# A change to a kernel

A Trainium2 kernel in raw Bass. Each change is traced through the code before it is run; then its result is given, and at the end why.

## The inputs

From the reference program:

~~~python
kernel_name = 'mk_sandwich_d1_jaxref_r4_c9ff54'
~~~

The reference program's inputs, by name, type and shape:

~~~text
L0_attn_x: float32 [8, 512, 256]
L0_attn_in_proj_w: float32 [512, 256]
L0_attn_conv_w: float32 [512, 4]
L0_attn_x_proj_w: float32 [33, 512]
L0_attn_dt_proj_w: float32 [512, 1]
L0_attn_dt_proj_b: float32 [512]
L0_attn_A_log: float32 [512, 16]
L0_attn_D: float32 [512]
L0_attn_out_proj_w: float32 [256, 512]
L0_attn_norm_w: float32 [256]
L0_attn_norm_b: float32 [256]
L0_ffn_gate_w: float32 [256, 8]
L0_ffn_sh_gate: float32 [256, 512]
L0_ffn_sh_up: float32 [256, 512]
L0_ffn_sh_down: float32 [512, 256]
L0_ffn_rt_gate: float32 [8, 256, 512]
L0_ffn_rt_up: float32 [8, 256, 512]
L0_ffn_rt_down: float32 [8, 512, 256]
~~~

## The kernel

This version passes the check below. Parts that the changes do not touch are left out, as marked.

~~~python
from contextlib import ExitStack
import numpy as np
import concourse.bass as bass
from concourse import mybir
from concourse.alu_op_type import AluOpType as ALU
F32 = mybir.dt.float32
BF16 = mybir.dt.bfloat16
I32 = mybir.dt.int32
U32 = mybir.dt.uint32
ACT = mybir.ActivationFunctionType
AX = mybir.AxisListType
P = 128
EPS = 1e-5
HALF_ROOT = float(np.sqrt(0.5))
LN_MARGIN = 2e-9
def build(nc, x, winT, conv_w, xprojT, dt_w, dt_b, A_log, D, woutT, norm_w, norm_b,
          gate_w, sh_gate, sh_up, sh_down, rt_gate, rt_up, rt_down, out):
    NB, L, DIM = x.shape
    DIN = winT.shape[1]
    N = A_log.shape[1]
    TAPS = conv_w.shape[1]
    KC = DIM // P
    C = DIN // P
    J = L // P
    NT = NB * J
    TOK = NB * L
    E, _, FF = rt_gate.shape
# ... lines 28 to 34 stand in the diff
    xn_d = nc.dram_tensor("xn_rows", (TOK, DIM), F32).ap()
    xnT_d = nc.dram_tensor("xn_columns", (NB, P, KC * L), F32).ap()
    xs_d = nc.dram_tensor("slot_in", (SLOT_TILES * P, DIM), F32).ap()
    y_d = nc.dram_tensor("slot_out", (SLOT_TILES * P, DIM), F32).ap()
    ctx = ExitStack()
    with ctx:
        def sb(name, shape, dt=F32, where=ctx):
            return where.enter_context(nc.sbuf_tensor(name, shape, dt))
        def sem(name):
            return ctx.enter_context(nc.semaphore(name))
# ... lines 45 to 50 stand in the diff
        mone = sb("mone", [P, 1])
        zrow = sb("zrow", [P, DIM])
        carrier = sb("carrier", [P, 1])
        A = ExitStack()
        ctx.enter_context(A)
        win = sb("win", [P, KC, DIN], where=A)
        cw = sb("cw", [P, C, TAPS], where=A)
        xp = sb("xp", [P, C, 1 + G3], where=A)
        w_dt = sb("w_dt", [P, C, P], where=A)
        w_bc = sb("w_bc", [P, C, 4, G3], where=A)
        dtw = sb("dtw", [P, C], where=A)
        dtb = sb("dtb", [P, C], where=A)
        alog = sb("alog", [P, C, N], where=A)
        aneg = sb("aneg", [P, C, N], where=A)
        dcol = sb("dcol", [P, C], where=A)
        wout = sb("wout", [P, C, DIM], where=A)
        nw = sb("nw", [P, KC], where=A)
        nb_ = sb("nb", [P, KC], where=A)
# ... lines 69 to 90 stand in the diff
        xnTb = sb("xnTb", [P, KC, L], where=A)
        bst = [sb(f"bst{i}", [P, J, 6], where=A) for i in range(4)]
        mv = [sb(f"mv{i}", [P, J, 2], where=A) for i in range(4)]
        lnv = [sb(f"lnv{i}", [P, J], where=A) for i in range(4)]
        rstd = [sb(f"rstd{i}", [P, J], where=A) for i in range(4)]
        nmr = [sb(f"nmr{i}", [P, J], where=A) for i in range(4)]
# ... lines 97 to 100 left out
        wg = sb("wg", [P, E, KC, FF], where=WG)
        WG.close()
        HALF = NT // 2
        fx1 = sb("fx1", [P, HALF, DIM], where=M)
        sb("wg_rest", [P, E * KC * FF - HALF * DIM], where=M)
        wu = sb("wu", [P, E, KC, FF], where=M)
        wd = sb("wd", [P, E, FC, DIM], where=M)
        SH = ExitStack()
        ctx.enter_context(SH)
        shg = sb("shg", [P, KC, FF], where=SH)
        shu = sb("shu", [P, KC, FF], where=SH)
        shd = sb("shd", [P, FC, DIM], where=SH)
        xg = [sb("xg0", [P, KC, L], where=SH)]
        SH.close()
        fx0 = sb("fx0", [P, HALF, DIM], where=M)
        ysh = sb("ysh", [P, NT, DIM], where=M)
        sg = [sb(f"sg{i}", [P, FF], where=M) for i in range(2)]
        xg.append(sb("xg1", [P, KC, L], where=M))
        xsl = [sb(f"xsl{i}", [P, DIM], where=M) for i in range(2)]
        xsT = [sb(f"xsT{i}", [P, KC, P], where=M) for i in range(2)]
        MS = ExitStack()
        ctx.enter_context(MS)
        actS = [sb(f"actS{i}", [P, FC, L], where=MS) for i in range(2)]
# ... lines 124 to 149 left out
        xrow = [sb(f"xrow{i}", [P, J, DIM], where=R) for i in range(2)]
# ... lines 151 to 159 left out
        aexp = sem("aexp")
        zeroed = sem("zeroed")
        x_loaded = sem("x_loaded")
# ... lines 163 to 169 stand in the diff
        weighted = sem("weighted")
        summed = sem("summed")
        vf = sem("vector_front_chain")
        vb = sem("vector_back_chain")
        sf = sem("scalar_chain")
# ... lines 175 to 183 left out
        xh_ready = sem("xh_ready")
        dtin_ready = sem("dtin_ready")
        proj_ready = sem("proj_ready")
        z_done = sem("z_done")
        sq_ready = sem("sq_ready")
        soft_ready = sem("soft_ready")
# ... lines 190 to 196 stand in the diff
        x1_normed = sem("x1_normed")
        x1_ready = sem("x1_ready")
        xn_ready = sem("xn_ready")
# ... lines 200 to 205 left out
        xnT_kept = sem("xnT_kept")
# ... lines 207 to 257 left out
        def _(sp):
# ... lines 259 to 274 left out
            sp.dma_start(xs_d.rearrange("(t p) c -> p t c", p=P),
                         zrow[:].unsqueeze(1).broadcast_to([P, SLOT_TILES, DIM])).then_inc(slots_zeroed, 16)
# ... lines 277 to 312 left out
            for b in range(2, NB):
                sp.wait_ge(scattered[b % 2], 16 * J * (b // 2))
# ... lines 315 to 321 left out
            def load_residual(dst, h):
                for g in range(NB // 2):
                    rows = slice((h * NB // 2 + g) * J, (h * NB // 2 + g + 1) * J)
                    sp.dma_start(dst[:, g * J:(g + 1) * J, :], x1t_v[:, rows, :]).then_inc(f_loaded[h], 16)
            sp.wait_ge(s_down, 2 * NB)
            load_residual(fx0, 0)
            with sp.Fori(0, SLOT_TILES - 4, 2) as s:
# ... lines 329 to 341 left out
            for h, src in enumerate((fx0, fx1)):
                with sp.Fori(h * NQ // 2, (h + 1) * NQ // 2 - 1, 2) as q:
# ... lines 344 to 348 left out
        def _(pool):
            nc.gpsimd.memset(zrow[:], 0.0).then_inc(zeroed, 1)
            nc.gpsimd.memset(ident[:], 0.0).then_inc(ident_made, 1)
# ... lines 352 to 384 stand in the diff
            pool.wait_ge(xn_stored, 16 * NB)
            nc.gpsimd.iota(iotaEi[:], pattern=[[1, E]], base=-E, channel_multiplier=0)
            nc.gpsimd.iota(iotaJi[:], pattern=[[1, SLOT_TILES]], base=0, channel_multiplier=0)
# ... lines 388 to 396 left out
            for b in range(NB):
                pool.wait_ge(xrow_loaded[b % 2], 16 * (b // 2 + 1))
                nc.gpsimd.tensor_tensor(xrow[b % 2][:], xrow[b % 2][:],
                                        score[:, b * J:(b + 1) * J].unsqueeze(2).broadcast_to([P, J, DIM]),
                                        ALU.mult).then_inc(xrow_scaled, 1)
                pool.wait_ge(xrow_scaled, b + 1)
                for j in range(J):
                    t = b * J + j
# ... lines 405 to 418 left out
        def _(act):
# ... lines 420 to 423 left out
            nc.scalar.activation(alog[:], alog[:], ACT.Exp).then_inc(aexp, 1)
            act.wait_ge(setup, 1)
            def inv_std(i, b):
                act.wait_ge(mv_ready[i], b + 1)
                nc.scalar.activation(lnv[i][:], mv[i][:, :, 1], ACT.Ln, bias=epsc[:]).then_inc(rs_ready[i], 1)
                act.wait_ge(rs_ready[i], 2 * b + 1)
                nc.scalar.activation(rstd[i][:], lnv[i][:], ACT.Exp, scale=-0.5).then_inc(rs_ready[i], 1)
            def normed(i, b, dst, src):
                act.wait_ge(mv_ready[i], b + 1)
                nc.scalar.activation(lnv[i][:], mv[i][:, :, 1], ACT.Ln, bias=epsc[:])
                nc.scalar.activation(nmr[i][:], mv[i][:, :, 0], ACT.Identity, scale=-1.0).then_inc(rs_ready[i], 1)
                act.wait_ge(rs_ready[i], 3 * b + 1)
                nc.scalar.activation(rstd[i][:], lnv[i][:], ACT.Exp, scale=-0.5).then_inc(rs_ready[i], 1)
                act.wait_ge(rs_ready[i], 3 * b + 2)
                for j in range(J):
                    last = nc.scalar.activation(nmr[i][:, j:j + 1], nmr[i][:, j:j + 1], ACT.Identity,
                                                scale=rstd[i][:, j:j + 1])
                last.then_inc(rs_ready[i], 1)
                act.wait_ge(rs_ready[i], 3 * b + 3)
                for j in range(J):
# ... lines 444 to 458 stand in the diff
                            act.wait_ge(inproj_ready, C * f)
# ... lines 460 to 480 stand in the diff
                        last = nc.scalar.activation(acc[:, c], psF[:], ACT.Identity,
                                                    scale=dtw[:, c:c + 1], bias=dtb[:, c:c + 1])
# ... lines 483 to 560 stand in the diff
                u = g * FC + c
                act.wait_ge(s_up, u + 1)
                if not (isinstance(u, int) and u < 2):
                    act.wait_ge(s_act, u - 1)
                nc.scalar.activation(sg[c % 2][:], psY[:, c % 2], ACT.Silu).then_inc(s_silu, 1)
            def sh_keep(g):
                for h in range(2):
                    act.wait_ge(s_down, 2 * g + h + 1)
                    nc.scalar.activation(ysh[:, bass.ds(g * J + 2 * h, 2), :].rearrange("p a c -> p (a c)"),
                                         (psF, psG)[h][:], ACT.Identity).then_inc(s_kept, 1)
# ... lines 571 to 581 left out
            with act.Fori(2, NB - 3, 2) as g:
# ... lines 583 to 592 left out
            def rt_silu(s, i):
# ... lines 594 to 596 left out
                nc.scalar.activation(sg[i][:], psY[:, i], ACT.Silu).then_inc(r_silu, 1)
            def rt_out(s, i):
# ... lines 599 to 601 left out
                nc.scalar.activation(yo[i][:], (psF, psG)[i][:, 0:DIM], ACT.Identity).then_inc(yo_ready, 1)
# ... lines 603 to 610 left out
            with act.Fori(2, SLOT_TILES - 2, 2) as s:
# ... lines 612 to 620 left out
            def fin(q, i):
                act.wait_ge(f_mv, q + 1)
                nc.scalar.activation(fln[i][:], fmv[i][:, :, 1], ACT.Ln, bias=epsc[:])
                nc.scalar.activation(fnm[i][:], fmv[i][:, :, 0], ACT.Identity, scale=-1.0).then_inc(f_rs, 1)
                act.wait_ge(f_rs, 3 * q + 1)
                nc.scalar.activation(frs[i][:], fln[i][:], ACT.Exp, scale=-0.5).then_inc(f_rs, 1)
                act.wait_ge(f_rs, 3 * q + 2)
                for h in range(2):
                    last = nc.scalar.activation(fnm[i][:, h:h + 1], fnm[i][:, h:h + 1], ACT.Identity,
                                                scale=frs[i][:, h:h + 1])
                last.then_inc(f_rs, 1)
                act.wait_ge(f_rs, 3 * q + 3)
                for h in range(2):
                    last = nc.scalar.activation(fy[i][:, h, :], fy[i][:, h, :], ACT.Identity,
                                                scale=frs[i][:, h:h + 1], bias=fnm[i][:, h:h + 1])
                last.then_inc(f_normed, 1)
            with act.Fori(0, NT // 2 - FRING + 1, FRING) as q:
                for i in range(FRING):
                    fin(q + i, i)
        VF_PER = 10
        VB_PER = 2
        @block.vector
# ... lines 643 to 649 stand in the diff
            for g in range(4):
                nc.vector.tensor_copy(w_bc[:, :, g, :], xp[:, :, 1:1 + G3])
            dve.wait_ge(ident_made, 2)
            nc.vector.tensor_tensor(sel_f[:], ident[:, 0:G3], ident[:, 64:64 + G3], ALU.add).then_inc(vf, 1)
            dve.wait_ge(vf, 1)
            nc.vector.tensor_tensor(sel[:], sel_f[:], ident[:, 96:96 + G3], ALU.add)
            dve.wait_ge(aexp, 1)
            nc.vector.tensor_scalar(aneg[:], alog[:], -1.0, None, ALU.mult).then_inc(setup, 1)
            VF0 = 1
            class Chain:
                def __init__(self, s, per, base):
                    self.s, self.per, self.base, self.n = s, per, base, 0
                def link(self, b, ins):
                    self.n += 1
                    ins.then_inc(self.s, 1)
                    dve.wait_ge(self.s, b * self.per + self.base + (self.n - 1) % self.per + 1)
            cf = Chain(vf, VF_PER, VF0)
            cb = Chain(vb, VB_PER, 0)
            def stats(i, chain, b, src):
                for j in range(J):
                    last = nc.vector.bn_stats(out=bst[i][:, j, :], in_=src[:, j, :])
                chain.link(b, last)
                nc.vector.memset(carrier[:], 0.0)
                for j in range(J):
                    last = nc.vector.bn_aggr(out=mv[i][:, j, :], in_=bst[i][:, j, :])
                last.then_inc(mv_ready[i], 1)
            def normed(i, b, dst, src):
                dve.wait_ge(rs_ready[i], 2 * (b + 1))
                dve.wait_ge(mv_ready[i], b + 1)
                for j in range(J):
                    last = nc.vector.tensor_scalar(dst[:, j, :], src[:, j, :], mv[i][:, j, 0:1],
                                                   rstd[i][:, j:j + 1], ALU.subtract, ALU.mult)
                return last
            def front(f, par, slot_):
                first = isinstance(f, int) and f == 0
                if slot_ == 1:
                    dve.wait_ge(x_loaded, 16 * (f + 1))
                    stats(0, cf, f, xin)
                if slot_ == 3:
# ... lines 689 to 696 stand in the diff
                            last = nc.vector.scalar_tensor_tensor(
                                out=acc[:, c, s:L], in0=sq[:, c, 0:L - s],
                                scalar=cw[:, c, TAPS - 1 - s:TAPS - s], in1=acc[:, c, s:L],
                                op0=ALU.mult, op1=ALU.add)
                            if s == TAPS - 1:
# ... lines 702 to 708 stand in the diff
                    cf.link(f, last)
                    nc.vector.tensor_copy(parts[par][64:P], rest[64:P]).then_inc(parts_ready, 1)
# ... lines 711 to 733 stand in the diff
                                                       (psF, psG)[h][:],
                                                       h0[par][:, 2 * h:2 * h + 2].rearrange("p a c -> p (a c)"),
                                                       ALU.add)
# ... lines 737 to 750 stand in the diff
            def beside(i, par, do_front, do_back, d):
                if do_back:
                    back(i - 1, 1 - par, d)
# ... lines 754 to 787 stand in the diff
                ins.then_inc(rc, 1)
                dve.wait_ge(rc, rn[0])
            def bt(a):
                return a.unsqueeze(2).broadcast_to([P, NT, E])
            def be(a):
                return a.unsqueeze(1).broadcast_to([P, NT, E])
# ... lines 794 to 797 left out
            link(nc.vector.tensor_copy(iotaE[:], iotaEi[:]))
            nc.vector.tensor_reduce(out=mx[:], in_=logits[:], axis=AX.X, op=ALU.max).then_inc(mx_ready, 1)
            dve.wait_ge(mx_ready, 1)
            link(nc.vector.tensor_tensor(q[:], logits[:], bt(mx[:]), ALU.is_equal))
            link(nc.vector.tensor_tensor(q[:], q[:], be(iotaE[:]), ALU.mult))
            link(nc.vector.tensor_reduce(out=mn[:], in_=q[:], axis=AX.X, op=ALU.min))
            nc.vector.tensor_tensor(oh[:], be(iotaE[:]), bt(mn[:]), ALU.is_equal).then_inc(oh_ready, 1)
            def sh_act(g, gp, c):
                u = g * FC + c
                dve.wait_ge(s_silu, u + 1)
                if c == 0 and not (isinstance(g, int) and g < 2):
                    dve.wait_ge(s_down, 2 * (g - 1))
                nc.vector.tensor_tensor(actS[gp][:, c], sg[c % 2][:], psY[:, 2 + c % 2], ALU.mult).then_inc(s_act, 1)
# ... lines 811 to 813 left out
            link(nc.vector.tensor_copy(cnt[:].rearrange("p t e -> p (t e)"), psC[:, 0:NT * E]))
            for e in range(E):
                last = nc.vector.tensor_tensor_scan(incl[:, :, e], onesT[:], cnt[:, :, e], 0.0, ALU.mult, ALU.add)
            link(last)
            link(nc.vector.tensor_tensor(q[:].rearrange("p t e -> p (t e)"), psB[:, 0:NT * E],
                                         incl[:].rearrange("p t e -> p (t e)"), ALU.add))
            link(nc.vector.tensor_tensor(q[:], q[:], cnt[:], ALU.subtract))
            link(nc.vector.tensor_scalar(ti[:], incl[:, NT - 1, :], float(P - 1), None, ALU.add))
# ... lines 822 to 840 left out
            def copy_xsT(s, i):
# ... lines 842 to 844 left out
                nc.vector.tensor_copy(xsT[i][:].rearrange("p k t -> p (k t)"), psB[:, 0:KC * P]).then_inc(xsT_copied, 1)
            def rt_act(s, i):
# ... lines 847 to 849 left out
                nc.vector.tensor_tensor(actN[i][:], sg[i][:], psY[:, 2 + i], ALU.mult).then_inc(r_act, 1)
            def copy_actT(s, i):
# ... lines 852 to 854 left out
                nc.vector.tensor_copy(actT[i][:].rearrange("p k t -> p (k t)"), psC[:]).then_inc(actT_copied, 1)
# ... lines 856 to 875 left out
            def fin_sum(q, i):
                dve.wait_ge(gathered[i], (32 // FRING) * (q - i) + 32)
                nc.vector.tensor_tensor(fy[i][:], fy[i][:], ysh[:, bass.ds(2 * q, 2), :], ALU.add).then_inc(f_chain, 1)
# ... lines 879 to 887 left out
            def fin_out(q, i, dst, first):
                dve.wait_ge(f_normed, q + 1)
                pair = dst[:, bass.ds(2 * (q - first), 2), :]
                nc.vector.tensor_tensor(pair, fy[i][:], pair, ALU.add).then_inc(f_ready, 1)
# ... lines 892 to 903 left out
        def _(pe):
# ... lines 905 to 907 left out
            def bcast_row(dst, par, r):
                return nc.tensor.matmul(dst[:], sel[:, r:r + 1].broadcast_to([P, P]), parts[par][:],
# ... lines 910 to 916 stand in the diff
                        pe.wait_ge(parts_ready, 2 * f)
                    if not (isinstance(f, int) and f < 2):
                        pe.wait_ge(ao_done, f - 1)
                    for k in range(KC):
                        for j in range(J):
# ... lines 922 to 959 stand in the diff
                    else:
                        pe.wait_ge(z_done, fronts + 1)
                        pe.wait_ge(parts_ready, 2 * (fronts + 1))
                    for k in range(KC):
                        for j in range(J):
# ... lines 965 to 1014 stand in the diff
                    pe.wait_ge(xg_loaded[i], 8 * (g - i) + 16)
                if not (isinstance(u, int) and u < 2):
                    pe.wait_ge(s_act, u - 1)
                for w, bank in ((shg, psY[:, c % 2]), (shu, psY[:, 2 + c % 2])):
                    for k in range(KC):
# ... lines 1020 to 1026 stand in the diff
            pe.wait_ge(oh_ready, 1)
            oh = rt["oh"][:].rearrange("p t e -> p (t e)")
            nc.tensor.matmul(psB[:, 0:NT * E], upper[:], oh, start=True, stop=True).then_inc(rank_ready, 1)
            nc.tensor.matmul(psC[:, 0:NT * E], ones[:], oh, start=True, stop=True).then_inc(rank_ready, 1)
            def sh_down_(g, gp):
                pe.wait_ge(s_act, (g + 1) * FC)
                for j in range(J):
                    if j % 2 == 0 and not (isinstance(g, int) and g == 0):
                        pe.wait_ge(s_kept, 2 * g + j // 2 - 1)
                    for c in range(FC):
                        last = nc.tensor.matmul((psF, psG)[j // 2][:, (j % 2) * DIM:(j % 2 + 1) * DIM],
# ... lines 1038 to 1044 left out
            with pe.Fori(2, NB - 1, 2) as g:
# ... lines 1046 to 1050 left out
            def xsT_(s, i):
                pe.wait_ge(xsl_loaded[i], 8 * (s - i) + 16)
                if not (isinstance(s, int) and s == 0):
                    pe.wait_ge(xsT_copied, s)
                for k in range(KC):
                    last = nc.tensor.transpose(psB[:, k * P:(k + 1) * P], xsl[i][:, k * P:(k + 1) * P], ident[:])
# ... lines 1057 to 1144 left out
~~~

## The check

Each version is built for the chip and then run in the instruction-level simulator with its race detector on. The run must end, and the outputs must be finite and agree with the reference within bounds. A version can fail by a data race, a semaphore race, a deadlock, NaN or inf, wrong values, a read of memory that it has not written, or a refusal by the build. The simulator fills memory that was never written with NaN and refuses most reads of bytes that still belong to an earlier tile.

## Change 1, to the kernel above

~~~diff
--- before.py
+++ after.py
@@ -28,7 +28,14 @@
     FC = FF // P
     SLOT_TILES = (TOK + E * (P - 1)) // P
     CL = C * L
-    RING = 4
+    H = 2
+    CH = C // H
+    Q = H * N
+    RD = 4
+    RS = 8
+    SUM_LAG = 3
+    AHEAD = 3
+    C_FROM = 21
     FRING = 8
     G3 = 2 * N
     x1_d = nc.dram_tensor("x1_rows", (TOK, DIM), F32).ap()
@@ -45,6 +52,7 @@
         ps = [ctx.enter_context(nc.psum_tensor(f"bank{i}", [P, 512], F32)) for i in range(4, 8)]
         psY = ctx.enter_context(nc.psum_tensor("psY", [P, C, L], F32))
         psB, psC, psF, psG = ps
+        psX = psY[:, CH:C]
         ident = sb("ident", [P, P])
         logits = sb("logits", [P, NT, E])
         epsc = sb("epsc", [P, 1])
@@ -69,22 +77,23 @@
         gw = sb("gw", [P, KC, E], where=A)
         sel_f = sb("sel_f", [P, G3], where=A)
         sel = sb("sel", [P, G3], BF16, where=A)
-        decay = [sb(f"decay{i}", [P, C, L], where=A) for i in range(RING)]
-        st = [sb(f"state{i}", [P, C, L], where=A) for i in range(RING)]
+        decay = [sb(f"decay{i}", [P, CH, L], where=A) for i in range(RD)]
+        st = [sb(f"state{i}", [P, CH, L], where=A) for i in range(RS)]
         dt = [sb(f"dt{i}", [P, C, L], where=A) for i in range(2)]
         xh = [sb(f"xh{i}", [P, C, L], where=A) for i in range(2)]
         acc = sb("acc", [P, C, L], where=A)
         tmp = sb("tmp", [P, C, L], where=A)
         yv = sb("yv", [P, C, L], where=A)
         sq = sb("sq", [P, C, L], where=A)
-        bbc = [sb(f"bbc{i}", [P, L], where=A) for i in range(RING)]
+        cbc = sb("cbc", [P, N, L], where=A)
         parts = [sb(f"parts{i}", [P, L], BF16, where=A) for i in range(2)]
         rest = sb("rest", [P, L], where=A)
         xin = sb("xin", [P, J, DIM], where=A)
         xres = sb("xres", [P, J, DIM], where=A)
         h0 = [sb(f"h0_{i}", [P, J, DIM], where=A) for i in range(2)]
-        h1 = sb("h1", [P, J, DIM], where=A)
-        hT = sb("hT", [P, KC, L], where=A)
+        lt = sb("lt", [P, C, L], where=A)
+        h1 = lt[:, 0:C // 2].rearrange("p c (j d) -> p (c j) d", d=DIM)
+        hT = lt[:, C // 2:C]
         ao = sb("ao", [P, J, DIM], where=A)
         x1 = sb("x1", [P, J, DIM], where=A)
         xn = sb("xn", [P, J, DIM], where=A)
@@ -163,7 +172,7 @@
         xres_loaded = sem("xres_loaded")
         b_bcast = sem("b_bcast")
         c_bcast = sem("c_bcast")
-        b_copied = sem("b_copied")
+        c_copied = sem("c_copied")
         decay_ready = sem("decay_ready")
         bx_ready = sem("bx_ready")
         scanned = sem("scanned")
@@ -190,7 +199,7 @@
         loss_ready = sem("loss_ready")
         parts_ready = sem("parts_ready")
         dt_ready = sem("dt_ready")
-        yv_done = sem("yv_done")
+        y_kept = sem("y_kept")
         ys_ready = sem("ys_ready")
         oproj_ready = sem("oproj_ready")
         ao_done = sem("ao_done")
@@ -352,33 +361,29 @@
             pool.wait_ge(ident_made, 1)
             nc.gpsimd.affine_select(out=ident[:], in_=ident[:], compare_op=ALU.not_equal, fill=1.0, base=0,
                                     pattern=[[-1, P]], channel_multiplier=1).then_inc(ident_made, 1)
-            def input_step(b, par, d):
-                n = b * N + d
-                if d == 0:
-                    pool.wait_ge(xh_ready, b + 1)
-                pool.wait_ge(b_copied, n + 1)
-                if not (isinstance(n, int) and n < RING):
-                    pool.wait_ge(summed, n - RING + 1)
-                nc.gpsimd.tensor_tensor(st[d % RING][:], xh[par][:],
-                                        bbc[d % RING][:].unsqueeze(1).broadcast_to([P, C, L]),
-                                        ALU.mult).then_inc(bx_ready, 1)
+            def weigh(i, q):
+                h, n = divmod(q, N)
+                k = i * Q + q
+                if h == 0:
+                    pool.wait_ge(c_copied, i * N + n + 1)
+                pool.wait_ge(scanned, k + 1)
+                w = st[q % RS]
+                nc.gpsimd.tensor_tensor(w[:], w[:], cbc[:, n].unsqueeze(1).broadcast_to([P, CH, L]),
+                                        ALU.mult).then_inc(weighted, 1)
             def loss(f, par):
                 pool.wait_ge(soft_ready, f + 1)
-                nc.gpsimd.tensor_tensor(yv[:], yv[:], dt[par][:], ALU.subtract).then_inc(loss_ready, 1)
-            def front_loss(i, par, d):
-                if d == N - 2:
-                    loss(i + 1, 1 - par)
+                nc.gpsimd.tensor_tensor(lt[:], lt[:], dt[par][:], ALU.subtract).then_inc(loss_ready, 1)
+            def iteration(i, par, do_front):
+                for q in range(Q):
+                    weigh(i, q)
+                    if do_front and q == 24:
+                        loss(i + 1, 1 - par)
             loss(0, 0)
-            for d in range(N):
-                input_step(0, 0, d)
-                front_loss(0, 0, d)
-            with pool.Fori(1, NB - 2, 2) as b:
-                for q in range(2):
-                    for d in range(N):
-                        input_step(b + q, (1 + q) % 2, d)
-                        front_loss(b + q, (1 + q) % 2, d)
-            for d in range(N):
-                input_step(NB - 1, 1, d)
+            iteration(0, 0, True)
+            with pool.Fori(1, NB - 2, 2) as i:
+                iteration(i, 1, True)
+                iteration(i + 1, 0, True)
+            iteration(NB - 1, 1, False)
             pool.wait_ge(xnT_kept, 16 * NB)
             pool.wait_ge(logit_kept, NB)
             pool.wait_ge(x1_stored, 16 * NB)
@@ -444,15 +449,16 @@
                     last = nc.scalar.activation(dst[:, j, :], src[:, j, :], ACT.Identity,
                                                 scale=rstd[i][:, j:j + 1], bias=nmr[i][:, j:j + 1])
                 return last
-            def front(f, par, slot_):
+            def front(f, par, q):
                 first = isinstance(f, int) and f == 0
-                if slot_ == 2:
+                if q == 2:
                     inv_std(0, f)
-                if slot_ == 4:
+                if q == 6:
                     if not first:
                         act.wait_ge(h1T_ready, KC * f)
+                        act.wait_ge(dt_ready, f)
                     normed(1, f, h1, h0[par]).then_inc(h1_ready, 1)
-                if slot_ == 5:
+                if q == 10:
                     for k in range(KC):
                         act.wait_ge(h1T_ready, KC * f + k + 1)
                         if k == 0 and not first:
@@ -460,21 +466,21 @@
                         last = nc.scalar.activation(hT[:, k], (psF, psG)[k][:], ACT.Identity,
                                                     scale=nw[:, k:k + 1], bias=nb_[:, k:k + 1])
                     last.then_inc(hT_ready, 1)
-                if slot_ in (6, 7):
-                    for c in (0, 1) if slot_ == 6 else (2, 3):
+                if q in (12, 14):
+                    for c in (0, 1) if q == 12 else (2, 3):
                         act.wait_ge(inproj_ready, C * f + c + 1)
                         if c == 0 and not first:
                             act.wait_ge(dt_ready, f)
                         nc.scalar.activation(acc[:, c], (psF, psG)[c % 2][:], ACT.Identity,
                                              scale=cw[:, c, TAPS - 1:TAPS])
                         nc.scalar.activation(sq[:, c], (psF, psG)[c % 2][:], ACT.Identity).then_inc(tap_done, 1)
-                if slot_ == 9:
+                if q == 17:
                     act.wait_ge(conv_done, C * (f + 1))
                     if not (isinstance(f, int) and f < 2):
-                        act.wait_ge(yv_done, f - 1)
+                        act.wait_ge(y_kept, H * (f - 1))
                     nc.scalar.activation(xh[par][:], acc[:], ACT.Silu).then_inc(xh_ready, 1)
                     ln_exp_tables()
-                if slot_ == 10:
+                if q == 20:
                     act.wait_ge(dtin_ready, f + 1)
                     act.wait_ge(xh_ready, f + 1)
                     for c in range(C):
@@ -483,78 +489,86 @@
                     last.then_inc(z_done, 1)
                     act.wait_ge(z_done, f + 1)
                     nc.scalar.activation(tmp[:], acc[:], ACT.Abs).then_inc(sf, 1)
-                if slot_ == 11:
+                if q == 21:
                     act.wait_ge(sf, 4 * f + 1)
                     nc.scalar.activation(tmp[:], tmp[:], ACT.Exp, scale=-1.0).then_inc(sf, 1)
-                if slot_ == 12:
+                if q == 22:
                     act.wait_ge(sf, 4 * f + 2)
-                    if not (isinstance(f, int) and f < 2):
-                        act.wait_ge(oproj_ready, 2 * f - 2)
-                    nc.scalar.activation(yv[:], tmp[:], ACT.Identity, bias=1.0).then_inc(sf, 1)
+                    nc.scalar.activation(lt[:], tmp[:], ACT.Identity, bias=1.0).then_inc(sf, 1)
                     act.wait_ge(sf, 4 * f + 3)
-                    nc.scalar.activation(yv[:], yv[:], ACT.Identity, bias=mone[:]).then_inc(sf, 1)
+                    nc.scalar.activation(lt[:], lt[:], ACT.Identity, bias=mone[:]).then_inc(sf, 1)
+                if q == 23:
                     act.wait_ge(sf, 4 * f + 4)
-                    nc.scalar.activation(dt[par][:], yv[:], ACT.Ln, bias=1.0).then_inc(soft_ready, 1)
+                    nc.scalar.activation(dt[par][:], lt[:], ACT.Ln, bias=1.0).then_inc(soft_ready, 1)
                     nc.scalar.activation(sq[:], tmp[:], ACT.Square, scale=HALF_ROOT).then_inc(sq_ready, 1)
-            def back(b, slot_):
-                if slot_ == 1:
-                    act.wait_ge(yv_done, b + 1)
+            def back(b, q):
+                if q == 4:
+                    act.wait_ge(y_kept, H * (b + 1))
                     nc.scalar.activation(yv[:], yv[:], ACT.Silu).then_inc(ys_ready, 1)
                     ln_exp_tables()
-                if slot_ == 8:
+                if q == 10:
                     act.wait_ge(xres_loaded, 16 * (b + 1))
                     normed(2, b, x1, ao).then_inc(x1_normed, 1)
-                if slot_ == 13:
+                if q == 15:
                     normed(3, b, xn, x1).then_inc(xn_ready, 1)
-                if slot_ == 14:
+                if q == 23:
                     for k in range(KC):
                         act.wait_ge(xnT_ready, KC * b + k + 1)
                         last = nc.scalar.activation(xnTb[:, k], (psF, psG)[k][:], ACT.Identity)
                     last.then_inc(xnT_copied, 1)
-            def copy_b(n, r):
-                act.wait_ge(b_bcast, n + 1)
-                if not (isinstance(n, int) and n < RING):
-                    act.wait_ge(bx_ready, n - RING + 1)
-                nc.scalar.activation(bbc[r][:], psB[:], ACT.Identity).then_inc(b_copied, 1)
-            def decays(n, par, d):
-                if not (isinstance(n, int) and n < RING):
-                    act.wait_ge(scanned, n - RING + 1)
-                for c in range(C):
-                    e = nc.scalar.activation(decay[d % RING][:, c, 1:L], dt[par][:, c, 1:L], ACT.Exp,
-                                             scale=aneg[:, c, d:d + 1])
+            def keep_c(b, n):
+                act.wait_ge(c_bcast, b * N + n + 1)
+                if not (isinstance(b, int) and b == 0):
+                    act.wait_ge(weighted, (b - 1) * Q + N + n + 1)
+                nc.scalar.activation(cbc[:, n], psC[:], ACT.Identity).then_inc(c_copied, 1)
+            def decays(k, par, q):
+                h, n = divmod(q, N)
+                if not (isinstance(k, int) and k < RD):
+                    act.wait_ge(scanned, k - RD + 1)
+                for c in range(CH):
+                    e = nc.scalar.activation(decay[q % RD][:, c, 1:L], dt[par][:, h * CH + c, 1:L], ACT.Exp,
+                                             scale=aneg[:, h * CH + c, n:n + 1])
                 e.then_inc(decay_ready, 1)
             def iteration(i, par, do_front, do_back, last):
-                for d in range(N):
-                    n = i * N + d
-                    if d == N - 1 and not last:
-                        act.wait_ge(dt_ready, i + 2)
-                    if not (last and d == N - 1):
-                        decays(n + 1, par if d < N - 1 else 1 - par, (d + 1) % N)
-                    if not (last and d >= N - 2):
-                        copy_b(n + 2, (d + 2) % RING)
+                for q in range(Q):
+                    ahead = q + AHEAD
+                    if ahead < Q:
+                        decays(i * Q + ahead, par, ahead)
+                    elif not last:
+                        if ahead == Q:
+                            act.wait_ge(dt_ready, i + 2)
+                        decays(i * Q + ahead, 1 - par, ahead - Q)
+                    if not do_back:
+                        if q + 2 < N:
+                            keep_c(i, q + 2)
+                    elif q + Q - C_FROM - 1 < N:
+                        keep_c(i, q + Q - C_FROM - 1)
+                    if do_front and q > C_FROM:
+                        keep_c(i + 1, q - C_FROM - 1)
                     if do_back:
-                        back(i - 1, d)
+                        back(i - 1, q)
                     if do_front:
-                        front(i + 1, 1 - par, d)
-            for s in range(N):
-                front(0, 0, s)
-            copy_b(0, 0)
-            copy_b(1, 1)
+                        front(i + 1, 1 - par, q)
+            for q in range(Q):
+                front(0, 0, q)
+            keep_c(0, 0)
+            keep_c(0, 1)
             act.wait_ge(dt_ready, 1)
-            decays(0, 0, 0)
+            for q in range(AHEAD):
+                decays(q, 0, q)
             iteration(0, 0, True, False, False)
             with act.Fori(1, NB - 2, 2) as i:
                 iteration(i, 1, True, True, False)
                 iteration(i + 1, 0, True, True, False)
             iteration(NB - 1, 1, False, True, True)
-            for s in range(2):
-                back(NB - 1, s)
+            for q in range(10):
+                back(NB - 1, q)
             for dst, src in ((shg, sh_gate), (shu, sh_up), (shd, sh_down)):
                 act.dma_start(dst[:], src.rearrange("(k p) n -> p k n", p=P)).then_inc(sh_loaded, 16)
             act.wait_ge(xnT_kept, 16 * (NB - 1))
             act.dma_start(xg[0][:].rearrange("p k t -> p (k t)"), xnT_d[0]).then_inc(xg_loaded[0], 16)
-            for s in range(2, N):
-                back(NB - 1, s)
+            for q in range(10, Q):
+                back(NB - 1, q)
             act.wait_ge(mx_ready, 1)
             nc.scalar.activation(score[:], mx[:], ACT.Sigmoid).then_inc(score_ready, 1)
             def sh_silu(g, c):
@@ -643,7 +657,7 @@
         def _(dve):
             nc.vector.memset(epsc[:], EPS)
             nc.vector.memset(mone[:], -1.0)
-            for i in range(RING):
+            for i in range(RD):
                 nc.vector.memset(decay[i][:], 0.0)
             dve.wait_ge(consts, 16 * NCONST)
             nc.vector.tensor_copy(w_dt[:], xp[:, :, 0:1].broadcast_to([P, C, P]))
@@ -689,8 +703,8 @@
                     normed(0, f, h0[par], xin).then_inc(h0_ready, 1)
                     dve.wait_ge(h0_ready, f + 1)
                     stats(1, cf, f, h0[par])
-                if slot_ in (7, 8):
-                    pair = (0, 1) if slot_ == 7 else (2, 3)
+                if slot_ in (13, 15):
+                    pair = (0, 1) if slot_ == 13 else (2, 3)
                     dve.wait_ge(tap_done, C * f + pair[1] + 1)
                     for s in range(1, TAPS):
                         for c in pair:
@@ -702,7 +716,7 @@
                                 last.then_inc(conv_done, 1)
                         if s < TAPS - 1:
                             cf.link(f, last)
-                if slot_ == 12:
+                if slot_ == 19:
                     dve.wait_ge(proj_ready, f + 1)
                     cf.link(f, nc.vector.tensor_copy(parts[par][:], psG[:]))
                     last = nc.vector.tensor_tensor(rest[64:P], psG[64:P, :], parts[par][64:P], ALU.subtract)
@@ -711,23 +725,25 @@
                     dve.wait_ge(parts_ready, 2 * f + 1)
                     nc.vector.tensor_tensor(parts[par][96:P], rest[96:P], parts[par][96:P],
                                             ALU.subtract).then_inc(parts_ready, 1)
-                if slot_ == 14:
+                if slot_ == 26:
                     dve.wait_ge(loss_ready, f + 1)
                     dve.wait_ge(sq_ready, f + 1)
-                    cf.link(f, nc.vector.scalar_tensor_tensor(out=yv[:], in0=yv[:], scalar=LN_MARGIN, in1=sq[:],
+                    cf.link(f, nc.vector.scalar_tensor_tensor(out=lt[:], in0=lt[:], scalar=LN_MARGIN, in1=sq[:],
                                                               op0=ALU.add, op1=ALU.min))
-                    cf.link(f, nc.vector.tensor_tensor(tmp[:], tmp[:], yv[:], ALU.subtract))
+                    cf.link(f, nc.vector.tensor_tensor(tmp[:], tmp[:], lt[:], ALU.subtract))
                     nc.vector.scalar_tensor_tensor(out=dt[par][:], in0=acc[:], scalar=0.0, in1=tmp[:],
                                                    op0=ALU.max, op1=ALU.add).then_inc(dt_ready, 1)
+            def keep_y(b, h, par):
+                dve.wait_ge(summed, b * Q + (h + 1) * N)
+                if h == 0 and not (isinstance(b, int) and b == 0):
+                    dve.wait_ge(oproj_ready, 2 * b)
+                for c in range(CH):
+                    last = nc.vector.scalar_tensor_tensor(out=yv[:, h * CH + c], in0=xh[par][:, h * CH + c],
+                                                          scalar=dcol[:, h * CH + c:h * CH + c + 1], in1=psY[:, c],
+                                                          op0=ALU.mult, op1=ALU.add)
+                last.then_inc(y_kept, 1)
             def back(b, par, slot_):
-                if slot_ == 0:
-                    dve.wait_ge(summed, N * (b + 1))
-                    for c in range(C):
-                        last = nc.vector.scalar_tensor_tensor(out=yv[:, c], in0=xh[par][:, c],
-                                                              scalar=dcol[:, c:c + 1], in1=psY[:, c],
-                                                              op0=ALU.mult, op1=ALU.add)
-                    last.then_inc(yv_done, 1)
-                if slot_ == 3:
+                if slot_ == 8:
                     for h in range(2):
                         dve.wait_ge(oproj_ready, 2 * b + h + 1)
                         last = nc.vector.tensor_tensor(ao[:, 2 * h:2 * h + 2].rearrange("p a c -> p (a c)"),
@@ -737,14 +753,14 @@
                     last.then_inc(ao_done, 1)
                     dve.wait_ge(ao_done, b + 1)
                     stats(2, cb, b, ao)
-                if slot_ == 9:
+                if slot_ == 11:
                     dve.wait_ge(xres_loaded, 16 * (b + 1))
                     dve.wait_ge(x1_normed, b + 1)
                     nc.vector.tensor_tensor(x1[:], x1[:], xres[:], ALU.add).then_inc(x1_ready, 1)
-                if slot_ == 10:
+                if slot_ == 12:
                     dve.wait_ge(x1_ready, b + 1)
                     stats(3, cb, b, x1)
-                if slot_ == 15:
+                if slot_ == 26:
                     dve.wait_ge(logit_ready, b + 1)
                     nc.vector.tensor_copy(logits[:, bass.ds(b * J, J), :].rearrange("p j e -> p (j e)"),
                                           psF[:, 0:J * E]).then_inc(logit_kept, 1)
@@ -754,34 +770,41 @@
                 if do_front:
                     front(i + 1, 1 - par, d)
             def iteration(i, par, do_front, do_back):
-                for d in range(N):
-                    n = i * N + d
-                    dve.wait_ge(decay_ready, n + 1)
-                    dve.wait_ge(bx_ready, n + 1)
-                    w = st[d % RING]
-                    nc.vector.tensor_tensor_scan(w[:].rearrange("p c t -> p (c t)"),
-                                                 decay[d % RING][:].rearrange("p c t -> p (c t)"),
-                                                 w[:].rearrange("p c t -> p (c t)"),
+                for q in range(Q):
+                    h, n = divmod(q, N)
+                    k = i * Q + q
+                    if q == 0:
+                        dve.wait_ge(xh_ready, i + 1)
+                    dve.wait_ge(b_bcast, k + 1)
+                    if not (isinstance(k, int) and k == 0):
+                        dve.wait_ge(scanned, k)
+                    nc.vector.tensor_tensor(psX, xh[par][:, h * CH:(h + 1) * CH],
+                                            psB[:].unsqueeze(1).broadcast_to([P, CH, L]),
+                                            ALU.mult).then_inc(bx_ready, 1)
+                    dve.wait_ge(decay_ready, k + 1)
+                    if not (isinstance(k, int) and k < RS):
+                        dve.wait_ge(summed, k - RS + 1)
+                    dve.wait_ge(bx_ready, k + 1)
+                    nc.vector.tensor_tensor_scan(st[q % RS][:].rearrange("p c t -> p (c t)"),
+                                                 decay[q % RD][:].rearrange("p c t -> p (c t)"),
+                                                 psX.rearrange("p c t -> p (c t)"),
                                                  0.0, ALU.mult, ALU.add).then_inc(scanned, 1)
-                    late = d in (0, 3)
-                    if not late:
-                        beside(i, par, do_front, do_back, d)
-                    dve.wait_ge(c_bcast, n + 1)
-                    dve.wait_ge(scanned, n + 1)
-                    nc.vector.tensor_tensor(w[:], w[:],
-                                            psC[:].unsqueeze(1).broadcast_to([P, C, L]),
-                                            ALU.mult).then_inc(weighted, 1)
-                    if late:
-                        beside(i, par, do_front, do_back, d)
-            for s in range(N):
-                front(0, 0, s)
+                    if n == SUM_LAG - 1:
+                        if h == 1:
+                            keep_y(i, 0, par)
+                        elif do_back:
+                            keep_y(i - 1, 1, 1 - par)
+                    beside(i, par, do_front, do_back, q)
+            for q in range(Q):
+                front(0, 0, q)
             iteration(0, 0, True, False)
             with dve.Fori(1, NB - 2, 2) as i:
                 iteration(i, 1, True, True)
                 iteration(i + 1, 0, True, True)
             iteration(NB - 1, 1, False, True)
-            for s in range(N):
-                back(NB - 1, 1, s)
+            keep_y(NB - 1, 1, 1)
+            for q in range(Q):
+                back(NB - 1, 1, q)
             rn = [0]
             def link(ins):
                 rn[0] += 1
@@ -910,7 +933,7 @@
                                         start=True, stop=True)
             def front(f, par, slot_):
                 first = isinstance(f, int) and f == 0
-                if slot_ == 4:
+                if slot_ == 9:
                     pe.wait_ge(h1_ready, f + 1)
                     if not first:
                         pe.wait_ge(z_done, f)
@@ -922,38 +945,38 @@
                             last = nc.tensor.transpose((psF, psG)[k][:, j * P:(j + 1) * P],
                                                        h1[:, j, k * P:(k + 1) * P], ident[:])
                         last.then_inc(h1T_ready, 1)
-                if slot_ in (5, 6):
+                if slot_ in (11, 13):
                     pe.wait_ge(hT_ready, f + 1)
-                    for c in (0, 1) if slot_ == 5 else (2, 3):
+                    for c in (0, 1) if slot_ == 11 else (2, 3):
                         if c >= 2:
                             pe.wait_ge(tap_done, C * f + c - 1)
                         for k in range(KC):
                             last = nc.tensor.matmul((psF, psG)[c % 2][:], win[:, k, c * P:(c + 1) * P], hT[:, k],
                                                     start=(k == 0), stop=(k == KC - 1))
                         last.then_inc(inproj_ready, 1)
-                if slot_ == 9:
+                if slot_ == 18:
                     pe.wait_ge(xh_ready, f + 1)
-                    for c in range(C):
-                        last = nc.tensor.matmul(psF[:], w_dt[:, c], xh[par][:, c], start=(c == 0), stop=(c == C - 1))
-                    last.then_inc(dtin_ready, 1)
-                if slot_ == 10:
                     for c in range(C):
                         last = nc.tensor.matmul(psG[:], w_bc[:, c].rearrange("p g r -> p (g r)"), xh[par][:, c],
                                                 start=(c == 0), stop=(c == C - 1))
                     last.then_inc(proj_ready, 1)
+                if slot_ == 19:
+                    for c in range(C):
+                        last = nc.tensor.matmul(psF[:], w_dt[:, c], xh[par][:, c], start=(c == 0), stop=(c == C - 1))
+                    last.then_inc(dtin_ready, 1)
             def back(b, slot_, fronts):
-                if slot_ in (1, 2):
+                if slot_ in (5, 6):
                     pe.wait_ge(ys_ready, b + 1)
                     pe.wait_ge(z_done, fronts)
                     pe.wait_ge(parts_ready, 2 * fronts)
-                    h = slot_ - 1
+                    h = slot_ - 5
                     for j in (2 * h, 2 * h + 1):
                         for c in range(C):
                             last = nc.tensor.matmul((psF, psG)[h][:, (j % 2) * DIM:(j % 2 + 1) * DIM],
                                                     yv[:, c, j * P:(j + 1) * P], wout[:, c],
                                                     start=(c == 0), stop=(c == C - 1))
                     last.then_inc(oproj_ready, 1)
-                if slot_ == 13:
+                if slot_ == 22:
                     pe.wait_ge(xn_ready, b + 1)
                     if isinstance(fronts, int) and fronts == NB:
                         pe.wait_ge(ao_done, b + 1)
@@ -965,50 +988,68 @@
                             last = nc.tensor.transpose((psF, psG)[k][:, j * P:(j + 1) * P],
                                                        xn[:, j, k * P:(k + 1) * P], ident[:])
                         last.then_inc(xnT_ready, 1)
-                if slot_ == 14:
+                if slot_ == 25:
                     pe.wait_ge(xnT_copied, b + 1)
                     for j in range(J):
                         for k in range(KC):
                             last = nc.tensor.matmul(psF[:, j * E:(j + 1) * E], xnTb[:, k, j * P:(j + 1) * P],
                                                     gw[:, k], start=(k == 0), stop=(k == KC - 1))
                     last.then_inc(logit_ready, 1)
-                if slot_ == 15:
+                if slot_ == 28:
                     pe.wait_ge(logit_kept, b + 1)
+            def spread_c(b, par, n):
+                if n == 0:
+                    pe.wait_ge(parts_ready, 2 * (b + 1))
+                if not (isinstance(b, int) and b == 0 and n == 0):
+                    pe.wait_ge(c_copied, b * N + n)
+                bcast_row(psC, par, N + n).then_inc(c_bcast, 1)
+            def total(i, q):
+                h, n = divmod(q, N)
+                k = i * Q + q
+                pe.wait_ge(weighted, k + 1)
+                if n == 0 and not (isinstance(k, int) and k == 0):
+                    pe.wait_ge(y_kept, H * i + h)
+                for c in range(CH):
+                    s = nc.tensor.matmul(psY[:, c], ident[:], st[q % RS][:, c], start=(n == 0), stop=(n == N - 1))
+                s.then_inc(summed, 1)
             def iteration(i, par, do_front, do_back, last):
-                for d in range(N):
-                    n = i * N + d
-                    pe.wait_ge(weighted, n + 1)
-                    if not (last and d == N - 1):
-                        bcast_row(psC, par if d < N - 1 else 1 - par, N + (d + 1) % N).then_inc(c_bcast, 1)
-                    if not (last and d >= N - 3):
-                        if d == N - 3:
+                for q in range(Q):
+                    k = i * Q + q
+                    if not (last and q == Q - 1):
+                        pe.wait_ge(bx_ready, k + 1)
+                        if q == Q - 1:
                             pe.wait_ge(parts_ready, 2 * (i + 2))
-                        pe.wait_ge(b_copied, n + 3)
-                        bcast_row(psB, par if d < N - 3 else 1 - par, (d + 3) % N).then_inc(b_bcast, 1)
+                        bcast_row(psB, par if q < Q - 1 else 1 - par, (q + 1) % N).then_inc(b_bcast, 1)
+                    if not do_back:
+                        if q + 2 < N:
+                            spread_c(i, par, q + 2)
+                    elif q + Q - C_FROM < N:
+                        spread_c(i, par, q + Q - C_FROM)
+                    if do_front and q >= C_FROM:
+                        spread_c(i + 1, 1 - par, q - C_FROM)
                     if do_back:
-                        back(i - 1, d, i + 1)
+                        back(i - 1, q, i + 1)
                     if do_front:
-                        front(i + 1, 1 - par, d)
-                    if d == 0 and do_back:
-                        pe.wait_ge(yv_done, i)
-                    for c in range(C):
-                        s = nc.tensor.matmul(psY[:, c], ident[:], st[d % RING][:, c], start=(d == 0), stop=(d == N - 1))
-                    s.then_inc(summed, 1)
-            for s in range(N):
-                front(0, 0, s)
+                        front(i + 1, 1 - par, q)
+                    if q >= SUM_LAG:
+                        total(i, q - SUM_LAG)
+                    elif do_back:
+                        total(i - 1, Q + q - SUM_LAG)
+            for q in range(Q):
+                front(0, 0, q)
             pe.wait_ge(parts_ready, 2)
-            bcast_row(psC, 0, N).then_inc(c_bcast, 1)
-            for r in range(3):
-                if r > 0:
-                    pe.wait_ge(b_copied, r)
-                bcast_row(psB, 0, r).then_inc(b_bcast, 1)
+            bcast_row(psB, 0, 0).then_inc(b_bcast, 1)
+            spread_c(0, 0, 0)
+            spread_c(0, 0, 1)
             iteration(0, 0, True, False, False)
             with pe.Fori(1, NB - 2, 2) as i:
                 iteration(i, 1, True, True, False)
                 iteration(i + 1, 0, True, True, False)
             iteration(NB - 1, 1, False, True, True)
-            for s in range(N):
-                back(NB - 1, s, NB)
+            for q in range(Q - SUM_LAG, Q):
+                total(NB - 1, q)
+            for q in range(Q):
+                back(NB - 1, q, NB)
             def sh_up_(g, c, i):
                 u = g * FC + c
                 if c == 0:
@@ -1020,7 +1061,7 @@
                         last = nc.tensor.matmul(bank, w[:, k, c * P:(c + 1) * P], xg[i][:, k],
                                                 start=(k == 0), stop=(k == KC - 1))
                 last.then_inc(s_up, 1)
-            pe.wait_ge(yv_done, NB)
+            pe.wait_ge(y_kept, H * NB)
             pe.wait_ge(sh_loaded, 48)
             sh_up_(0, 0, 0)
             sh_up_(0, 1, 0)
~~~

### Trace

1. Hunks in diff order.
 - Constants: RING goes. H, CH, Q, RD, RS, SUM_LAG, AHEAD and C_FROM arrive.
 - PSUM: `psX = psY[:, CH:C]`.
 - Region A tiles: decay and st become half width; 8 st slots; `cbc` replaces `bbc`; `lt` holds h1 and hT.
 - Semaphores: c_copied and y_kept replace b_copied and yv_done.
 - Pool: `weigh` multiplies st by cbc in place; `loss` works on lt.
 - Activation queue: slots renumbered, `keep_c`, half-width `decays`, and an epilogue split at `range(10)` instead of `range(2)`.
 - Vector: bx product into psX, scan into st, `keep_y`.
 - Tensor: `spread_c`, `total`, renumbered front and back; the later phase waits on `y_kept, H * NB`.

2. Sizes. `ident[:, 96:96 + G3]` within 128 columns and four groups of G3 filling 128 give G3=32 and N=16. psY holds C banks beside banks 4 to 7, so C=4 and L=512 (one bank each), hence J=4, DIN=512, CH=2 and Q=32. The (psF, psG)[k] pairs give KC=2 and DIM=256. `sg[c % 2]`, of width FF, takes one psY bank, so FF=512 and FC=4.

3. New operands. psX is banks 2 and 3; `total` writes psY[:, 0] and psY[:, 1]. The bx product has xh in SBUF and psB as its only PSUM input, and writes fp32 to PSUM. The scan takes decay from SBUF and psX from PSUM. `keep_y` also has one PSUM tensor input. `weigh` touches only SBUF, so the Trainium skill's PSUM page, which keeps GpSimd out of PSUM, is respected. h1 is lt[:, 0:2] seen as four rows of 256, and hT is lt[:, 2:4]; both shapes fit.

4. B broadcast. The prologue gives b_bcast=1. At k the tensor queue waits `bx_ready, k + 1` and then writes psB for k+1. The vector queue waits `b_bcast, k + 1`. For k=0, 1 and 255 (taking NB=8) the counts meet; the last trip skips its write. psX is rewritten after `scanned, k`. Closed.

5. C rows. Iteration 0: prologue n=0,1, then q=0..13 gives n=2..15. Spread for i+1: q=21..31 gives n=0..10, and the next q=0..4 gives 11..15. Keep: q=22..31 gives n=0..9, and the next q=0..5 gives 10..15. Each spread waits for the prior copy. Overwriting cbc[n] waits `weighted, (b - 1) * Q + N + n + 1`, the second-half use of row n. Closed.

6. State ring. Scan k waits `summed, k - RS + 1`, the total of k-8, issued on the tensor queue at k-5. `decays(k)` waits `scanned, k - RD + 1`. 32 is a multiple of 4 and of 8, so slots stay consistent across iterations. decay column 0 keeps its memset zero, so each chunk restarts. Closed.

7. y halves, as a deadlock question. At q=18 the vector queue finishes bx and scan, then waits summed i*32+16. The tensor queue's q=18 needs bx 18 and xh_ready, then issues total(15). xh_ready comes at activation q=17 after conv_done from vector q=15. total(16) at q=19 waits y_kept 2i+1. At q=2, `keep_y(i-1, 1)` likewise waits total(i-1, 31), issued at tensor q=2. No cycle. yv is rewritten after `oproj_ready, 2 * b`.

8. lt. h1 is rewritten after `act.wait_ge(dt_ready, f)`, the last vector use. lt is written at q=22, after inproj_ready C*f+4 was waited at q=14; that also covers the transposes, which come earlier on the tensor queue. Loss follows soft_ready. Vector slot 26 follows loss_ready, and activation q=29 waits dt_ready i+2. Vector link counts are still 1+1+4+2+2=10. Closed.

9. Region overlap. Does a tile loaded early in the next phase now lie on a live tile of A? The printed order is wg, wu, wd, then `shg`, `shu`, `shd`, `xg0`. Lines 97 to 100, which close A and open M, are left out; M at A's base is the natural reading, since no other room fits them.
 E: `Fori(0, NT // 2 - FRING + 1, FRING)` with FRING=8 makes NB a multiple of 4. `Fori(2, NB - 3, 2)` is non-empty only with NB at least 8 there. HALF is then at least 16, and a positive wg_rest of E*1024-HALF*256 needs E above 4. E=8 is the likely value.
 With E=8, wg, wu and wd take 32 KiB each, shg/shu/shd 4 KiB each from 98304, and xg0 is 110592 to 114688.

10. New A offsets in bytes, neglecting small padding: weights through sel 13712; decay 16384; st 32768; dt 16384; xh 16384; acc 8192; tmp 8192. yv therefore starts at 112016 and ends at 120208. xg0 covers 112016 to 114688 of yv. Before the change decay was 32768, so everything from st to sq lay 16384 higher: xg0 lay on xh1 and acc, both dead after the old slot 1 wait on yv_done. shg, shu and shd now lie on acc and tmp, dead after the last front.

11. Is yv dead when xg0 is loaded? The activation epilogue runs back(NB-1, 0..9), in which only `if q == 4` acts: it waits y_kept H*NB and writes yv with Silu, incrementing ys_ready. Three weight loads follow, then `act.wait_ge(xnT_kept, 16 * (NB - 1))`, which concerns batches up to NB-2, then the `xg[0]` load. The tensor queue's back slots 5 and 6 wait ys_ready NB and then read `yv[:, c, j * P:(j + 1) * P]`. The activation queue first depends on oproj_ready through ao and mv_ready[2] at q=10, which is after the load. No printed wait on that queue orders the load behind those matmuls, and none orders the Silu's own completion before it. The engines are unsynchronised except by semaphores, so the load can overwrite yv during the last output projection.

12. Space. A grows by 8 KiB (decay -16, bbc to cbc +24) to about 202 KiB, under the roughly 208 usable; the persistent tiles come on top, and the total is not formed exactly here.

13. Weighing. Pipeline counts, operands and aliases in lt close. The shifted layout leaves xg0's load over yv with no order against the matmuls that read it. This rests on E=8 and M at A's base, the values best supported. The race detector would be expected to meet this before any value comparison. The smaller risk is the space total. The forecast is a data race between the xg0 load and the last output projection's reads of yv.

Verdict before the run: it fails with a data race (chance of passing: 30 in 100).

### Result

The version failed with a data race.

~~~text
RaceCondition: Single-core race (core 0)
WRITE(xg0) without proper synchronization with prior op WRITE(yv) which is Activation instruction #1089, but this WRITE is only synchronized with Activation instructions through #1088. The current op is SDMA packets on HWDGE queue of Activation (qActDynamicHW) engines 0,1,2,3,4,5,6,7,8,9,10,11,12,13,14,15 (#3 on engine 0).
Prior Instruction I-2312 : ACT Activation wait:S[y_kept]>=16 out=[dt.float32@yv_set:[[2048, 128], [1, 2048]]] in=[dt.float32@yv_set:[[2048, 128], [1, 2048]], 0, 1, 0] func=ActivationFunctionType.Silu  update:S[ys_ready]++1
Current Instruction I-2318 : ACT DMACopy wait:S[xnT_kept]>=112 out=[dt.float32@xg0_set:[[1024, 128], [1, 1024]]] in=[dt.float32@xn_columns_set:[[1024, 128], [1, 1024]]] queue=qActDynamicHW mode=Copy oob_is_err=True cce_op=AluOpType.bypass single_packet=False ant_dge_precooked=True  update:S[xg_loaded0]+=16
~~~

## Trying a fix

Step 11 found it: the `xg0` load (I-2318), waiting only for `xnT_kept` 112, overwrites `yv` unordered after Silu I-2312. The load needs `oproj_ready` at 2*NB, which follows both projection reads and, through `ys_ready`, Silu. The three earlier loads lie on dead `acc` and `tmp`.

~~~diff
--- before.py
+++ after.py
@@ -567,4 +567,5 @@
                 act.dma_start(dst[:], src.rearrange("(k p) n -> p k n", p=P)).then_inc(sh_loaded, 16)
             act.wait_ge(xnT_kept, 16 * (NB - 1))
+            act.wait_ge(oproj_ready, 2 * NB)
             act.dma_start(xg[0][:].rearrange("p k t -> p (k t)"), xnT_d[0]).then_inc(xg_loaded[0], 16)
             for q in range(10, Q):
~~~

The final count of `oproj_ready` is 16 and comes after Silu and all reads of `yv`. The tensor queue reaches it through `ys_ready` and earlier totals, without later Activation work, so no cycle arises. No tile changes size. The remaining risk is another next-phase load, such as `wg`, `wd` or `xg1`, whose left-out wait no longer covers the tile now beneath it. Chance of passing: 80 in 100.

The patched version passed the check.

The patched version passed, so in the simulator the wait closes the race without a deadlock; it was not run on a chip. It cures the fault. On the layout of steps 9 and 10, both projection halves read the overlaid part of `yv`, so the full count is needed. The `xg0` load gives up its overlap with that projection; it could also follow the remaining `back` calls. That the three earlier loads lie on `acc` and `tmp` is likely, resting on left-out lines.

## Why change 1 failed

The deciding rule is that queue order does not hold a DMA back until an earlier activation on that queue completes: the load has to be ordered behind it. Before the change these bytes likely belonged to `xh1` and `acc`, and the wait on `yv_done` in old slot 1 covered their last use. A chip could be harmed, since the load can overwrite `yv` before the matmuls read it (not run).

The trace in hindsight. Step 11 decided it, on the layout of steps 9 and 10. Step 13 put forward the matmul reads, whereas the message names the Silu's write, which step 11 also covered. Steps 9 and 10 rested on E=8, which the printed inputs give, and on M at A's base, a guess over left-out lines; the message confirms that `xg0` meets `yv`, and its counts give NB=8, but it does not print E. That change 1 built settles the space doubt of step 12; the patched version's pass settles, for the simulator only, the deadlock question of step 7.

To carry over. When a change resizes, adds or removes tiles in a region whose bytes a later phase reuses, recompute which old tile each early load now covers, and check that the load is ordered, directly or through a chain of waits, after that tile's last write and last read.
